# A change to a kernel

A Trainium2 kernel in Tile. Each change is traced through the code before it is run; then its result is given, and at the end why.

## The inputs

From the reference program:

~~~python
kernel_name = 'mk_gnn_preln_d1_gnn_r8_e49cb8'
_drawn_inputs = setup_inputs
def setup_inputs(seed: int=0):
    np.random.seed(seed)
    _w = jnp.asarray
    def _rec_inputs():
        import jax
        import jax.numpy as jnp
        _gk = jax.random.key(seed)
        x = -0.0003713 + 1 * jax.random.normal(jax.random.fold_in(_gk, 1), (6250, 256), jnp.float32)
        src = jax.random.randint(jax.random.fold_in(_gk, 2), (100000,), 0, 6250, jnp.int32)
        dst = jax.random.randint(jax.random.fold_in(_gk, 3), (100000,), 0, 6250, jnp.int32)
        _o = jnp.argsort(dst, stable=True)
        src = src[_o]
        dst = dst[_o]
        return (x, src, dst)
    x, src, dst = _rec_inputs()
    def _L0_gnn_setup():
        import jax, jax.numpy as jnp
        import numpy as np
        N = 6250
        E = 100000
        C = 256
        NOUT = 64
        NL = 4
        def _glorot(key, shape):
            fan_in, fan_out = (shape[-2], shape[-1])
            lim = np.sqrt(6.0 / (fan_in + fan_out)).astype(np.float32)
            return jax.random.uniform(key, shape, jnp.float32, -lim, lim)
        key = jax.random.key(seed)
        ks = jax.random.split(key, 16)
        inp = {'x': jax.random.normal(ks[0], (N, C), jnp.float32), 'src': jax.random.randint(ks[1], (E,), 0, N, jnp.int32), 'dst': jax.random.randint(ks[2], (E,), 0, N, jnp.int32), 'W1s': _glorot(ks[3], (NL - 1, C, C)), 'b1s': jax.random.normal(ks[4], (NL - 1, C), jnp.float32) * 0.01, 'W2s': _glorot(ks[5], (NL - 1, C, C)), 'b2s': jax.random.normal(ks[6], (NL - 1, C), jnp.float32) * 0.01, 'W3s': _glorot(ks[7], (NL - 1, C, C)), 'b3s': jax.random.normal(ks[8], (NL - 1, C), jnp.float32) * 0.01, 'cW1': _glorot(ks[9], (C, C)), 'cb1': jax.random.normal(ks[10], (C,), jnp.float32) * 0.01, 'cW2': _glorot(ks[11], (C, NOUT)), 'cb2': jax.random.normal(ks[12], (NOUT,), jnp.float32) * 0.01, 'cW3': _glorot(ks[13], (NOUT, C)), 'cb3': jax.random.normal(ks[14], (C,), jnp.float32) * 0.01}
        return inp
    _L0_gnn_all = _L0_gnn_setup()
    _L0_gnn_in = {k: v for k, v in _L0_gnn_all.items() if k in ('W1s', 'b1s', 'W2s', 'b2s', 'W3s', 'b3s', 'cW1', 'cb1', 'cW2', 'cb2', 'cW3', 'cb3')}
    del _L0_gnn_all
    return {'x': x, 'src': src, 'dst': dst, 'L0_gnn_W1s': _L0_gnn_in['W1s'], 'L0_gnn_b1s': _L0_gnn_in['b1s'], 'L0_gnn_W2s': _L0_gnn_in['W2s'], 'L0_gnn_b2s': _L0_gnn_in['b2s'], 'L0_gnn_W3s': _L0_gnn_in['W3s'], 'L0_gnn_b3s': _L0_gnn_in['b3s'], 'L0_gnn_cW1': _L0_gnn_in['cW1'], 'L0_gnn_cb1': _L0_gnn_in['cb1'], 'L0_gnn_cW2': _L0_gnn_in['cW2'], 'L0_gnn_cb2': _L0_gnn_in['cb2'], 'L0_gnn_cW3': _L0_gnn_in['cW3'], 'L0_gnn_cb3': _L0_gnn_in['cb3']}
def setup_inputs(seed=0):
    import zlib
    import numpy as np
    out = dict(_drawn_inputs(seed))
    spreads = {}
    factors = {'x': 36.531,
     'L0_gnn_b1s': 64.0,
     'L0_gnn_b2s': 39.015,
     'L0_gnn_b3s': 29.823,
     'L0_gnn_cb1': 200.0,
     'L0_gnn_cb2': 200.0,
     'L0_gnn_cb3': 200.0}
    for name, (base, spread) in spreads.items():
        noise = np.random.default_rng([zlib.crc32(name.encode()), seed]).standard_normal(out[name].shape)
        drawn = base * np.exp(spread * noise) if base else spread * noise
        out[name] = jnp.asarray(drawn.astype(out[name].dtype))
    for name, factor in factors.items():
        out[name] = (out[name] * factor).astype(out[name].dtype)
    return out
~~~

## The kernel

This version passes the check below. Parts that the changes do not touch are left out, as marked.

~~~python
import math
from contextlib import ExitStack
import concourse.bass as bass
import concourse.tile as tile
from concourse import mybir
from concourse.masks import make_identity
from concourse._compat import with_exitstack
F32 = mybir.dt.float32
I32 = mybir.dt.int32
U8 = mybir.dt.uint8
U16 = mybir.dt.uint16
F32R = mybir.dt.float32r
BF16 = mybir.dt.bfloat16
AF = mybir.ActivationFunctionType
OP = mybir.AluOpType
PSUM = bass.MemoryType.PSUM
DRAM = bass.MemoryType.DRAM
P = 128
def reach(edges, nodes, blocks, z=4.0):
    m, f, caps, d = blocks * P, 0.0, [], 0
    up, down = math.log(1.0 / nodes), math.log(1.0 - 1.0 / nodes)
    for d in range(64):
        f = min(1.0, f + math.exp(math.lgamma(edges + 1) - math.lgamma(d + 1)
                                  - math.lgamma(edges - d + 1) + d * up + (edges - d) * down))
        while len(caps) < blocks and m * f - z * math.sqrt(m * f * (1.0 - f)) >= P * (len(caps) + 1):
            caps.append(d)
# ... lines 27 to 48 left out
):
    nc = tc.nc
    N, C = x.shape
    (E,) = src.shape
    NLAYER = W1s.shape[0]
    NOUT = cW2.shape[1]
    EPS = 1e-5
    KC = C // P
# ... lines 57 to 64 left out
    GN = 4
# ... lines 66 to 81 left out
    slots = dram.tile([P * NSLOT, 1], I32, name="slots")
# ... lines 83 to 85 left out
    def rows_io(ap, t0, n, sb, load):
        whole = n if t0 + n < NT or LAST == P else n - 1
        got = []
        if whole:
            d = ap[t0 * P:(t0 + whole) * P, :].rearrange("(t p) c -> p t c", p=P)
            s = sb[:, :whole, :]
            got.append(nc.sync.dma_start(out=s if load else d, in_=d if load else s))
        if whole < n:
            d = ap[(t0 + whole) * P:N, :]
            s = sb[:LAST, whole, :]
            got.append(nc.sync.dma_start(out=s if load else d, in_=d if load else s))
        return got
    def load_x(pool, t0, n):
        xt = pool.tile([P, GN, C], F32, name="xt", bufs=3)
        if t0 + n == NT and LAST < P:
            nc.vector.memset(xt[:, n - 1, :], 0.0)
        rows_io(x, t0, n, xt, True)
        return xt
    acc3 = acc.rearrange("p (t c) -> p t c", c=C)
    def norm_relu(pool):
        for t0, n in groups:
            xt = load_x(pool, t0, n)
            for i in range(n):
                stats = pool.tile([P, nc.vector.BN_STATS_DIM], F32, name="stats")
                nc.vector.bn_stats(stats, xt[:, i, :])
# ... lines 111 to 117 left out
                nc.vector.tensor_scalar(h, xt[:, i, :], mv[:, 0:1], rstd[:, 0:1],
# ... lines 119 to 121 left out
    with tc.tile_pool(name="prep", bufs=1) as prep, tc.tile_pool(
# ... lines 123 to 125 left out
    ) as pps, tc.tile_pool(name="prep_ps1", bufs=1, space=PSUM) as pps1:
# ... lines 127 to 160 left out
        before = prep.tile([P, P], F32, name="before")
        nc.vector.tensor_scalar(before, before_i, 0.0, None, op0=OP.is_gt)
# ... lines 163 to 175 left out
        tiles = prep.tile([P, NB], F32, name="tiles")
# ... lines 177 to 183 left out
        nc.tensor.matmul(prior, before, cnt, start=True, stop=True)
# ... lines 185 to 194 left out
        first = prep.tile([P, 1], F32, name="first")
        nc.vector.tensor_copy(first[:NB], start_t[:NB])
        begun = prep.tile([P, NSLOT], F32, name="begun")
        nc.vector.tensor_scalar(begun[:NT], iota_t[:NT], first[:NT, 0:1], None, op0=OP.is_ge)
        for s in range(0, NSLOT, 512):
            w = min(512, NSLOT - s)
            row = pps1.tile([1, 512], F32, name="row")
            nc.tensor.matmul(row[:, :w], ones[:NT, :1], begun[:NT, s:s + w], start=True, stop=True)
            nc.vector.tensor_scalar(off[:, s:s + w], row[:, :w], -1.0, float(C),
# ... lines 204 to 211 left out
        slot = prep.tile([P, EC], I32, name="slot")
# ... lines 213 to 215 left out
        nc.vector.tensor_scalar(slot, slot, 7, None, op0=OP.arith_shift_right)
        addr = prep.tile([P, EC], I32, name="addr")
        nc.vector.scalar_tensor_tensor(addr, lane, float(NSLOT), slot, op0=OP.mult, op1=OP.add)
        scatters = []
        for c in range(EC):
# ... lines 221 to 228 left out
            scatters.append(st.ins)
        norm_relu(norm)
        held = prep.tile([P, NSLOT], I32, name="held")
        ld = nc.sync.dma_start(out=held, in_=slots.rearrange("(p t) one -> p (t one)", p=P))
        for st in scatters:
            tc.add_manual_dep(
                ld.ins, st.name,
                mybir.DependencyInfo(mybir.DependencyClass.Sync, mybir.DependencyReason.DATA),
                reason="the scatters don't wait for each other",
            )
        nc.vector.tensor_scalar(idx, held, 7, None, op0=OP.arith_shift_right)
# ... lines 240 to 242 left out
    wpool = ctx.enter_context(tc.tile_pool(name="weights", bufs=1))
# ... lines 244 to 261 left out
    for l in range(NLAYER):
        layers.append((
# ... lines 264 to 271 left out
    work = ctx.enter_context(tc.tile_pool(name="work", bufs=2))
# ... lines 273 to 276 left out
    def aggregate(table):
        rows, hot, at = {}, {}, {}
# ... lines 279 to 286 left out
        with tc.manual_schedule(engines={mybir.EngineType.DVE}):
            for j in range(AHEAD):
                ready(j)
            for j in range(NTILE):
                if j % GR == 0:
                    _, at = nc.values_load_multi_w_load_instructions(
# ... lines 293 to 312 left out
    def mlp(weights, mid, table):
        w1, b1, w2, b2, w3, b3 = weights
        for t0, n in groups:
# ... lines 316 to 325 left out
            if table is None:
                xt = load_x(work, t0, n)
                nc.gpsimd.tensor_tensor(xt[:, :n, :], xt[:, :n, :],
                                        b3[:, None, :].to_broadcast([P, n, C]), OP.add)
                o = work.tile([P, GN, C], F32, name="o")
            for i in range(0, n, 2):
                m = min(2, n - i)
                ps = ps_m.tile([P, 2, C], F32, name="ps")
                for q in range(m):
                    cols = slice((i + q) * P, (i + q + 1) * P)
                    if table is None:
                        nc.tensor.matmul(ps[:, q, :], h2[:mid, 0, cols], w3, start=True, stop=True)
                    else:
                        for c in range(KC):
                            nc.tensor.matmul(ps[:, q, :], h2[:, c, cols], w3[:, c, :],
                                             start=(c == 0), stop=(c == KC - 1))
                if table is None:
                    nc.vector.tensor_tensor(o[:, i:i + m, :], ps[:, :m, :], xt[:, i:i + m, :], OP.add)
                else:
                    nc.vector.tensor_tensor(acc3[:, t0 + i:t0 + i + m, :], ps[:, :m, :],
                                            b3[:, None, :].to_broadcast([P, m, C]), OP.add)
# ... lines 347 to 384 left out
):
    nc = tc.nc
    N, C = x.shape
    (E,) = src.shape
    NLAYER = W1s.shape[0]
    NOUT = cW2.shape[1]
    EPS = 1e-5
    KC = C // P
# ... lines 393 to 396 left out
    GSUB = 64 // GD
# ... lines 398 to 401 left out
    W = 512
# ... lines 403 to 424 left out
    KS = [sum(n for _, n in g) for g in nodes_of]
# ... lines 426 to 469 left out
    mats = [dram.tile([P, n, NT * P], U8, name=f"mat{p}")
            for p, n in enumerate([4] * (BUILT // 4) + [BUILT % 4] * (BUILT % 4 > 0))]
    def rows_io(ap, t0, n, sb, load):
        whole = n if t0 + n < NT or LAST == P else n - 1
        got = []
        if whole:
            d = ap[t0 * P:(t0 + whole) * P, :].rearrange("(t p) c -> p t c", p=P)
            s = sb[:, :whole, :]
            got.append(nc.sync.dma_start(out=s if load else d, in_=d if load else s))
        if whole < n:
            for r0, r1 in ((0, LAST // 16 * 16), (LAST // 16 * 16, LAST)):
                d = ap[(t0 + whole) * P + r0:(t0 + whole) * P + r1, :]
                s = sb[r0:r1, whole, :]
                got.append(nc.sync.dma_start(out=s if load else d, in_=d if load else s))
# ... lines 484 to 492 left out
    def wrote(key, ins, scattered=False):
        for name, alone in written.setdefault(key, []):
            if scattered or alone:
                tc.declare_no_dep(ins.ins, name, reason="each row is written once")
        written[key].append((ins.ins.name, scattered))
# ... lines 498 to 506 left out
    def load_w(name, ap, pool, queue, **kw):
        k = ap.shape[0] // P
        w = pool.tile([P, k, ap.shape[1]], F32, name=name, **kw)
        queue.dma_start(out=w, in_=ap.rearrange("(k p) n -> p k n", p=P))
# ... lines 511 to 533 left out
    def fused(pool, w3_aps, w1_aps):
        loaded = []
        def load(l):
            if l < NLAYER:
                loaded.append((load_w("w3", w3_aps[l], pool, nc.scalar, bufs=2),
# ... lines 539 to 542 left out
        for l in range(NLAYER):
            w3, w1 = loaded[l]
            w3t = pool.tile([P, KC, C], F32, name="w3t", bufs=1)
            for k in range(KC):
                ps = ps_m.tile([P, W], F32, name="ps")
                for i in range(KC):
                    nc.tensor.transpose(ps[:, i * P:(i + 1) * P], w3[:, i, k * P:(k + 1) * P],
# ... lines 550 to 552 left out
            nc.gpsimd.tensor_copy(b3b, b3[l][:, :, None].to_broadcast([P, KC, P]))
# ... lines 554 to 566 left out
    def after(ins, reason, what=None):
# ... lines 568 to 575 left out
    def ask(n):
        for _ in range(min(n, len(asks))):
# ... lines 578 to 583 left out
    def look(pool):
        firsts_i = pool.tile([1, EB], I32, name="near_i", bufs=1)
        with nc.allow_non_contiguous_dma(reason="each tile's first destination"):
            nc.sync.dma_start(out=firsts_i, in_=bass.AP(tensor=dst.tensor, offset=dst.offset,
                                                        ap=[[0, 1], [P, EB]]))
        FAR = 1 << 20
# ... lines 590 to 625 left out
        at = pool.tile([P, 1], F32, name="at_f", bufs=1)
# ... lines 627 to 660 left out
        first = pool.tile([P, GSUB + 1], F32, name="first", bufs=1)
        nc.vector.tensor_scalar(first[:NSUB], less[:NSUB], at[:NSUB, 0:1], None, op0=OP.add)
        starts = pool.tile([NSUB, GSUB], I32, name="starts", bufs=1)
        nc.vector.tensor_scalar(starts, first[:NSUB, :GSUB], float(E - P), None, op0=OP.min)
        wd = pool.tile([P, GSUB, P], I32, name="wd", bufs=1)
        for q in range(GSUB):
            asks.append((wd[:NSUB, q, :], starts[:, q:q + 1]))
# ... lines 668 to 670 left out
        nc.vector.tensor_copy(whole[:NSUB], first[:NSUB, 0:1].to_broadcast([NSUB, P]))
# ... lines 672 to 676 left out
        for q0 in range(0, GSUB, H):
# ... lines 678 to 684 left out
            nc.vector.tensor_tensor(r[:NSUB], hi[:NSUB],
                                    node[:NSUB, cut, None].to_broadcast([NSUB, H, P]), OP.subtract)
# ... lines 687 to 725 left out
        nc.vector.scalar_tensor_tensor(wrong[:NSUB, 2:3], first[:NSUB, GSUB:], float(E),
# ... lines 727 to 745 left out
    def ranking(pool):
# ... lines 747 to 750 left out
        nc.gpsimd.tensor_copy(what[:, :, 0], place[:, 0:1].to_broadcast([P, NS]))
# ... lines 752 to 759 left out
        row = pool.tile([P, 2], F32, name="row", bufs=1)
        nc.vector.memset(row[:, 0:1], 0.0)
        for t in range(1, GD):
            nc.vector.tensor_scalar(row[:, 1:2], place, float(SUB * t), float(P - 1), op0=OP.is_ge,
                                    op1=OP.mult)
            nc.vector.tensor_tensor(row[:, 0:1], row[:, 0:1], row[:, 1:2], OP.add)
        nc.vector.tensor_scalar(row[:, 1:2], row[:, 0:1], 0.0, None, op0=OP.is_gt)
# ... lines 767 to 769 left out
        nc.vector.tensor_scalar(lag, lag, row[:, 0:1], None, op0=OP.add)
        this = pool.tile([P, P], F32, name="f", bufs=1)
        nc.vector.tensor_scalar(this, lag, 0.0, None, op0=OP.is_equal)
        nc.vector.tensor_scalar(lag, lag, -1.0, row[:, 1:2], op0=OP.is_equal, op1=OP.mult)
# ... lines 774 to 802 left out
        for d in range(2):
            hot = pool.tile([P, D2, NS], BF16, name=("f", "hi")[d], bufs=1)
            nc.vector.tensor_tensor(hot, deg[:, None, :].to_broadcast([P, D2, NS]),
                                    colf[:, d * D2:(d + 1) * D2, None].to_broadcast([P, D2, NS]),
                                    OP.is_equal)
            hots.append(hot)
# ... lines 809 to 811 left out
        at = pool.tile([P, NS], I32, name="at_i", bufs=1)
# ... lines 813 to 815 left out
        last = pool.tile([P, 1], F32, name="at_f", bufs=1)
        runs, pss = [], []
        def counts(d):
            for left in (one_b, upon):
# ... lines 820 to 822 left out
                pss.append(ps)
        counts(0)
        yield
        for d in range(2):
            run = pool.tile([P, D2, NS], F32, name=("rel", "near")[d], bufs=1)
            runs.append(run)
            flat = run.rearrange("p d g -> p (d g)")
            nc.vector.tensor_tensor_scan(flat, one_f[:, 0:1].to_broadcast([P, D2 * NS]),
                                         pss[2 * d][:, :D2 * NS], 0.0 if d == 0 else last[:, 0:1],
                                         op0=OP.mult, op1=OP.add)
            if d == 0:
                nc.vector.tensor_copy(last, flat[:, D2 * NS - 1:])
# ... lines 835 to 854 left out
    def normed(pool, ps_t, ps_z):
# ... lines 856 to 862 left out
        def load(t0):
# ... lines 864 to 867 left out
            for got in rows_io(x, t0, n, xs[t0], True):
                if t0 == 2 * G:
                    after(got, "the near edges come first", landed)
        def moments(s):
# ... lines 872 to 878 left out
            if (i0 + n) % G == 0 or i0 + n == NT:
# ... lines 880 to 883 left out
                stds.append((s, t0, m, std))
        def settle(s):
            while stds and stds[0][0] <= s:
                _, t0, m, std = stds.pop(0)
# ... lines 888 to 957 left out
    with tc.manual_schedule():
        with tc.tile_pool(name="prep", bufs=2) as prep, tc.tile_pool(
            name="ps_t", bufs=2, space=PSUM
        ) as ps_t, tc.tile_pool(name="ps_z", bufs=2, space=PSUM) as ps_z:
# ... lines 962 to 994 left out
            for h, _ in enumerate(rows, 4 * NLAYER):
# ... lines 996 to 1005 left out
        work = ctx.enter_context(tc.tile_pool(name="work", bufs=1))
        mat = {}
        weights = {}
        def load_weights(l):
            w2 = load_w("w2", W2s[l] if l < NLAYER else cW2, work, nc.sync)
            if l < NLAYER:
                w3 = work.tile([P, KC + 1, C], F32, name="w3")
                nc.sync.dma_start(out=w3.rearrange("p k c -> p (k c)"), in_=w31d[l])
            else:
                w3 = late.tile([2 * NOUT, C], F32, name="cw3", bufs=1)
                for o in (0, NOUT):
                    nc.sync.dma_start(out=w3[o:o + NOUT], in_=cW3)
                row = late.tile([P, C], F32, name="cb3r", bufs=1)
                nc.sync.dma_start(out=row, in_=bass.AP(tensor=cb3.tensor, offset=cb3.offset,
                                                       ap=[[0, P], [1, C]]))
                w3 = (w3, row)
            weights[l] = w2, w3
        batches = []
        for slot in range(BUILT):
# ... lines 1025 to 1027 left out
            if slot == TOP:
                batches.append((slot, None, 1, GSUB - BATCH))
        hot = {}
        pairs = {}
        def pair(hots, k):
            if k < len(batches):
                slot, s, half, q0 = batches[k]
                if s is None:
                    pairs[slot, 2] = hots.tile([P, 3, BATCH, 2], BF16, name="more", bufs=1)
                    nc.vector.tensor_copy(pairs[slot, 2], extra[:, :, :, None].to_broadcast(
                        [P, 3, BATCH, 2]))
                elif q0 == 0:
                    pairs[slot, half] = hots.tile([P, 3, GSUB, 2], BF16, name="pairs", bufs=3)
                    nc.scalar.copy(pairs[slot, half],
                                   clT[:, :, :, s, None].to_broadcast([P, 3, GSUB, 2]))
        def compare(o, values, which, op):
# ... lines 1044 to 1048 left out
            else:
                values = values.rearrange("p (n t) -> p n t", t=2)[:, None, :, :].to_broadcast(shape)
            nc.vector.tensor_tensor(o, values, which[:, :, None, :].to_broadcast(shape), op)
# ... lines 1052 to 1057 left out
        def low_hot(hots, k):
            if k < len(batches):
# ... lines 1060 to 1063 left out
                hot[k].append(lo)
# ... lines 1065 to 1073 left out
        def build(hots, ats, ps_b):
# ... lines 1075 to 1079 left out
            for k, (slot, s, half, q0) in enumerate(batches):
                if half == 0 and q0 == 0:
                    at = own_at[0] = ats.tile([P, NT, P], U8, name="at", bufs=2)
                more = k + 1 < len(batches) and batches[k + 1][1] is None
                sets = [hot.pop(k)] if held is None else [held, hot.pop(k)]
# ... lines 1085 to 1089 left out
                if more:
                    held = sets[0]
# ... lines 1092 to 1094 left out
                for m in range(BATCH):
                    for i, (hi, lo) in enumerate(sets):
                        mm = nc.tensor.matmul(bp[:, m * HW:(m + 1) * HW], lo[:, m, :], hi[:, m, :],
                                              start=(i == 0), stop=(i == len(sets) - 1))
                passed(SLOW if now[0] < PRE else BUILD * len(sets), mm)
# ... lines 1100 to 1123 left out
            at = chunks.tile([P, 4, CH * P], U8, name="at", bufs=5)
# ... lines 1125 to 1131 left out
        due, jobs, now, free = [], [], [0], [0]
        def later(n, fn):
            due.append((now[0] + n, fn))
        def job(first, last, fn):
            jobs.append((now[0] + first, now[0] + last, fn))
        queue = []
        def step(visit):
            g = queue[0]
            first, last = g["first"], g["last"]
            if now[0] < max(first, free[0]) or not (
                    visit or last <= now[0] or any(o["hurry"] for o in queue)):
                return
            g["steps"].pop(0)()
            free[0] = now[0] + (2 if g["hurry"] else 4)
            if g["steps"]:
                g["first"], g["last"] = now[0] + g["far"], now[0] + g["far"] + SPAN
            else:
                queue.pop(0)
        def tick(layer):
            now[0] += 1
            run = [f for t, f in due if t <= now[0]]
            due[:] = [(t, f) for t, f in due if t > now[0]]
# ... lines 1154 to 1156 left out
            for task in list(jobs):
                first, last, fn = task
                if first <= now[0] and (visit or last <= now[0]):
                    jobs.remove(task)
                    fn()
            if queue:
# ... lines 1163 to 1167 left out
        def split(j, m, z):
            nc.scalar.copy(XY[:, j:j + m, :C], z[:, :m, :])
            later(1, lambda: nc.vector.tensor_tensor(XY[:, j:j + m, C:], z[:, :m, :],
                                                     XY[:, j:j + m, :C].bitcast(F32), OP.subtract))
        def reload(l, j):
            if (l, j) in used and (l, j) in kept and l < NLAYER:
                wanted.append((l, j))
                bring()
        def bring():
            while wanted and lent[0] < BACK:
# ... lines 1178 to 1187 left out
                        for name in spread.get(l, ()):
                            tc.declare_no_dep(g.ins, name, reason="other rows are read")
                        waits(g, lies[l, j], "these rows were stored before")
                def back(j=j, z=z):
                    split(j, 1, z)
                    later(1, given)
                later(5, back)
        def given():
            lent[0] -= 1
            bring()
        first_x = {}
        def ask_first():
            assert not lent[0] and not wanted
            b0, n = panels[NLAYER][-1]
            for kind, b in [("s", 0)] + seq[b0:b0 + n]:
                z = first_x[kind, b] = work.tile([P, 1, C], F32, name="back", bufs=BACK)
                if kind == "s":
                    got = nc.gpsimd.indirect_dma_start(
                        out=z[:, 0, :], out_offset=None, in_=x[:, :],
                        in_offset=bass.IndirectOffsetOnAxis(ap=ids[:, b:b + 1], axis=0))
                    after(got, "rows are asked for evenly over a layer")
                else:
                    rows_io(x, b, 1, z, True)
                later(12, lambda z=z: nc.vector.tensor_tensor(
                    z[:, 0, :], z[:, 0, :], weights[NLAYER][1][1], OP.add))
        def mlp(l, blocks, h1, hurry, far):
            n = len(blocks)
            w = n * P
            end = l == NLAYER
            soon = 1 if hurry else 2
            h2, xts = [], []
            key = f"table{l + 1}"
            def runs_of(i, m):
                part = [(i + q, 1, *blocks[i + q]) for q in range(m)]
                if m == 2 and part[0][2] == "u" and part[1][2:] == ("u", part[0][3] + 1):
                    return [(i, 2, "u", part[0][3])]
                return part
            def second(i):
                if i == 0:
                    h2.append(work.tile([P, KC, W], F32, name="h2"))
                ps = ps_m.tile([P, W], F32, name="ps")
                for c in range(KC):
                    mm = nc.tensor.matmul(ps[:, :w], weights[l][0][:, c, i * P:(i + 1) * P],
                                          h1[:, c, :w], start=(c == 0), stop=(c == KC - 1))
                    passed(w * FULL32, mm)
                later(soon, lambda: nc.scalar.activation(h2[0][:, i, :w], ps[:, :w], AF.Relu,
                                                         bias=b2[l][:, i:i + 1]))
            front = -(-n // 2)
            def head_second():
                h2.append(work.tile([P, KC, W], F32, name="h2"))
                ps = ps_m.tile([P, W], F32, name="ps")
                halves = [(o, f, m) for o, f, m in ((0, 0, front), (NOUT, front, n - front)) if m]
                for c in range(KC):
                    for o, f, m in halves:
                        mm = nc.tensor.matmul(ps[o:o + NOUT, :m * P], weights[l][0][:, c, :],
                                              h1[:, c, f * P:(f + m) * P], start=(c == 0),
                                              stop=(c == KC - 1))
                    passed(front * P * FULL32, mm)
                def act():
                    for p1, c0, c1 in ((P, 0, n - front), (NOUT, n - front, front)):
                        if c1 > c0:
                            nc.scalar.activation(h2[0][:p1, 0, c0 * P:c1 * P],
                                                 ps[:p1, c0 * P:c1 * P], AF.Relu,
                                                 bias=b2[l][:p1, 0:1])
                later(soon, act)
            def head_rows():
                if hurry:
                    return
                for o, f, m in ((0, 0, front), (NOUT, front, n - front)):
                    if not m:
                        continue
                    xt = late.tile([P, 2, C], F32, name="xt", bufs=4)
                    for i, k, kind, b in runs_of(f, m):
                        if kind == "s":
                            got = nc.gpsimd.indirect_dma_start(
                                out=xt[:, i - f, :], out_offset=None, in_=x[:, :],
                                in_offset=bass.IndirectOffsetOnAxis(ap=ids[:, b:b + 1], axis=0))
                            after(got, "rows are asked for evenly over a layer")
                        else:
                            if b + k == NT and LAST < P:
# ... lines 1268 to 1282 stand in the diff
                        if q < m:
                            mm = nc.tensor.matmul(ps[:, q * C:(q + 1) * C],
                                                  h2[0][o:o + NOUT, 0, q * P:(q + 1) * P],
                                                  w3[o:o + NOUT, :], start=True, stop=True)
                    passed(C * FULL32, mm)
                def give(f, m, z):
                    for i, k, kind, b in runs_of(f, m):
                        if kind == "s":
                            place_rows("out", out[:, :], b, z[:, i - f, :])
                        else:
                            for got in rows_io(out, b, k, z[:, i - f:i - f + k, :], False):
                                wrote("out", got)
                def ended(f, m, ps, z, xt):
                    if not hurry:
                        nc.vector.tensor_tensor(z[:, :m, :],
                                                ps[:, :m * C].rearrange("p (q c) -> p q c", c=C),
                                                xt[:, :m, :], OP.add)
                        return
                    for q in range(m):
                        nc.vector.tensor_tensor(z[:, q, :], ps[:, q * C:(q + 1) * C],
                                                first_x[blocks[f + q]][:, 0, :], OP.add)
                for k, ((o, f, m), ps) in enumerate(zip(sets, pss)):
                    z = work.tile([P, 2, C], F32, name="zz", bufs=3)
                    xt = None if hurry else xts[k]
                    later(soon, lambda f=f, m=m, ps=ps, z=z, xt=xt: ended(f, m, ps, z, xt))
                    later(soon + 1, lambda f=f, m=m, z=z: give(f, m, z))
            def third(i):
                m = min(2, n - i)
                w3 = weights[l][1]
                ps = ps_m.tile([P, W], F32, name="ps")
                for q in range(m):
                    nodes = slice((i + q) * P, (i + q + 1) * P)
                    o = ps[:, q * C:(q + 1) * C]
                    for c in range(KC):
                        mm = nc.tensor.matmul(o, h2[0][:, c, nodes], w3[:, c, :],
                                              start=(c == 0), stop=(c == KC - 1))
                    passed(KC * C * FULL32, mm)
                v = ps[:, :m * C].rearrange("p (q c) -> p q c", c=C)
                z = work.tile([P, 2, C], F32, name="zz", bufs=3)
                later(soon, lambda: nc.vector.tensor_tensor(
                    z[:, :m, :], v, w3[:, KC:, :].to_broadcast([P, m, C]), OP.add))
                def store():
                    for i0, k, kind, b in runs_of(i, m):
                        rows = z[:, i0 - i:i0 - i + k, :]
                        if kind == "s":
                            place_rows(key, tables[l + 1][:, :], b, rows[:, 0, :])
                            spread.setdefault(l, []).append(written[key][-1][0])
                            if b < KS[l + 1]:
                                nc.sync.dma_start(out=owns[l + 1][b * P:(b + 1) * P, :],
                                                  in_=rows[:, 0, :])
                            placed[l] += 1
                            fresh = range(NS) if placed[l] == NS else ()
                        else:
                            got = rows_io(tables[l + 1], b, k, rows, False)
                            for g in got:
                                wrote(key, g)
                            fresh = range(b, b + k)
                            lies.update({(l, j): [g.ins.name for g in got] for j in fresh})
                        kept.update((l, j) for j in fresh)
                        if kind == "u" and all((l, j) in used for j in fresh):
                            split(b, k, rows)
                        else:
                            for j in fresh:
                                reload(l, j)
                    stored[l] += m
                    if stored[l] == NT:
                        layers[l + 1].begin()
                        later(1, lambda: load_weights(l + 1))
                later(2 * soon - 1, store)
            def seconds():
                passed(BURST)
                if end:
                    head_rows()
                    head_second()
                    return
                for i in range(KC):
                    second(i)
            def thirds():
                passed(BURST)
                if end:
                    head_third()
                    return
# ... lines 1365 to 1373 stand in the diff
                self.first, self.turn = None, None
                self.blocks = [(b, n, i) for b, n in nodes_of[l] for i in range(n)]
                self.order, self.acts, self.upto = [], [], []
                for g, (b, _, i) in enumerate(self.blocks):
                    k, r = len(self.order), caps[b + i] + (l == 0)
                    self.order += [(g, c) for c in range(r)]
                    self.acts += [(k + min(c + 2, r) - 1, self.pair, (g, c, r))
                                  for c in range(0, r, 2)]
                    self.acts.append((k + r - 1, self.whole, (g, r)))
                    self.upto.append(len(self.order))
                self.rows, self.own = {}, {}
            def ready(self):
                if self.first is None or not self.acts:
                    return False
                return now[0] >= ends[self.l] - 2 or clock[0] >= self.first + self.acts[0][0] * self.pace
            def meets(self):
                return False
            def begin(self):
                self.first = clock[0] + LAG
                self.pace = (begun[self.l] + work_of(self.l) - CLOSE - self.first) / len(self.order)
            def flow(self):
                if self.first is not None:
                    self.send(int((clock[0] - self.first + LAG) / self.pace) + 1)
            def send(self, upto):
                if self.l == 0:
                    upto = min(upto, self.upto[self.listed - 1])
                while self.sent < min(upto, len(self.order)):
                    g, c = self.order[self.sent]
                    b = self.blocks[g][0] + self.blocks[g][2]
                    if c % 2 == 0:
                        t = gath.tile([P, 2, C], F32, name="rows")
                    else:
                        t = self.rows[g, c - 1]
                    self.rows[g, c] = t
                    if c < caps[b]:
                        o = starts_of[b] + c
                        at = idxN[:, o:o + 1]
                    else:
                        at = ids[:, b:b + 1]
                    got = nc.gpsimd.indirect_dma_start(
                        out=t[:, c % 2, :], out_offset=None, in_=tables[self.l][:, :],
                        in_offset=bass.IndirectOffsetOnAxis(ap=at, axis=0),
                    )
                    if self.sent == 0 and self.l:
                        waits(got, [name for name, _ in written[f"table{self.l}"]], "rows are placed one by one")
                    after(got, "rows are asked for evenly over a layer")
                    placing[0] = False
                    self.sent += 1
            def advance(self):
                if self.first is None:
                    return
                self.flow()
                while self.ready():
                    k, fn, args = self.acts[0]
                    if self.l == 0 and args[0] >= self.listed:
                        return
                    self.acts.pop(0)
                    self.send(k + 1)
                    fn(*args)
            def fetch_own(self, g):
                if self.l and g < len(self.blocks):
                    b = self.blocks[g][0] + self.blocks[g][2]
                    self.own[g] = work.tile([P, C], F32, name="u", bufs=2)
                    nc.sync.dma_start(out=self.own[g], in_=owns[self.l][b * P:(b + 1) * P, :])
            def pair(self, g, c, r):
                rows = self.rows.pop((g, c))
                if c == 0:
                    nc.scalar.copy(sums, rows.rearrange("p h c -> p (h c)"))
                    if g == 0:
                        self.fetch_own(0)
                elif c + 1 < r:
                    nc.vector.tensor_tensor(sums, sums, rows.rearrange("p h c -> p (h c)"), OP.add)
                else:
                    nc.vector.tensor_tensor(sums[:, :C], sums[:, :C], rows[:, 0, :], OP.add)
                if c == 4:
                    if self.turn in jobs:
                        jobs.remove(self.turn)
                        self.turn[2]()
                    self.fetch_own(g + 1)
            def whole(self, g, r):
# ... lines 1454 to 1463 left out
            def finish(self, b, n, g, u):
                def turn():
# ... lines 1466 to 1480 left out
                    if g == n - 1:
                        mlp(self.l, [("s", b + q) for q in range(n)], h1, b == 0, far)
                far = FAR - 2 if b == self.blocks[-2][0] else FAR
                if b == 0:
                    later(2, turn)
                else:
                    job(far - 4, far - 4 + SPAN, turn)
                    self.turn = jobs[-1]
        def listed(pool, ps_b):
            pieces, G4 = [], NS // 6
            for g0 in range(0, NS, G4):
                lane = pool.tile([P, G4, P], BF16, name="lane", bufs=2)
                nc.vector.tensor_tensor(lane, lanes[:, None, :].to_broadcast([P, G4, P]),
                                        goal[:, 0, g0:g0 + G4, None].to_broadcast([P, G4, P]),
                                        OP.is_equal)
                block = pool.tile([P, G4, NS], BF16, name="block", bufs=2)
                nc.vector.tensor_tensor(block, lanes[:, None, :NS].to_broadcast([P, G4, NS]),
                                        goal[:, 1, g0:g0 + G4, None].to_broadcast([P, G4, NS]),
# ... lines 1499 to 1501 left out
                nc.vector.tensor_tensor(moved, block[:, :, None, :].to_broadcast(shape),
                                        what[:, g0:g0 + G4, :, None].to_broadcast(shape), OP.mult)
                pieces.append((g0, lane, moved))
                for _ in range(3 if g0 == 0 else 2):
# ... lines 1506 to 1517 left out
            at = pool.tile([P, NS], I32, name="at")
# ... lines 1519 to 1534 left out
            for _ in range(7):
                yield
            for b0, n in nodes_of[0]:
                r, o = wide_of[b0], starts_of[b0]
                shape = [P, n, r]
                some = pool.tile(shape, F32, name="some", bufs=1)
                nc.vector.tensor_tensor(some, colf[:, None, :r].to_broadcast(shape),
                                        got[:, 2, b0:b0 + n, None].to_broadcast(shape), OP.is_lt)
# ... lines 1543 to 1550 left out
                for _ in range(5):
# ... lines 1552 to 1563 left out
            nc.vector.tensor_copy(extra[:, 1], spot[:, 4:5].to_broadcast([P, BATCH]))
# ... lines 1565 to 1581 left out
            for j, b in enumerate(high):
# ... lines 1583 to 1585 left out
                for _ in range(4):
                    yield
            for _ in range(4):
                yield
            for b in high:
                cuts = [(0, SLOTS - 1, 0)] + [(SLOTS - 1, SLOTS, SLOTS)] * (b == NS - 1)
                m = sum(n for _, n, _ in cuts)
# ... lines 1593 to 1596 left out
                far = both[:, 2]
                nc.vector.tensor_scalar(far[:, :m], colf[:, :m], got[:, 2, b:b + 1], 1024.0,
                                        op0=OP.is_ge, op1=OP.mult)
                for e, n, o in cuts:
                    nc.vector.scalar_tensor_tensor(both[:, 1, o:o + n], hi[:, e:e + n], float(-P),
                                                   edges[:, e:e + n], op0=OP.mult, op1=OP.add)
                    nc.vector.tensor_tensor(both[:, 0, o:o + n], hi[:, e:e + n], far[:, e:e + n],
# ... lines 1604 to 1624 left out
                nc.vector.tensor_copy(weigh[:, :, c:c + 2],
                                      spot[:, 4:5, None].to_broadcast([P, GSUB, 2]))
# ... lines 1627 to 1634 left out
        last = [len(panels[l]) - 1 for l in range(NLAYER + 1)]
        units = [(0, -1, j) for j in range(PRE)] + [
            (l, p, j) for l in range(NLAYER + 1) for p in range(last[l] + 1) for j in range(NT)]
# ... lines 1638 to 1640 left out
        FAR, SPAN = 7, 6
        ends = [PRE + NT * sum(k + 1 for k in last[:l + 1]) for l in range(NLAYER + 1)]
        layers = [ByNode(l) for l in range(NLAYER + 1)]
        ready, ring = [PRE], {}
        def work_of(l):
            t = sum(n for _, n in panels[l]) * P * NT * 2 * KC * COLS
# ... lines 1647 to 1649 left out
            t += 2 * (len(nodes_of[l]) + last[l]) * BURST
# ... lines 1651 to 1682 left out
        def product(l, p, ps_a, beside):
# ... lines 1684 to 1688 left out
            agg = [ps_a.tile([P, W], F32, name="agg") for _ in range(KC)]
            for i, j in enumerate(ORDER):
                u = now[0]
# ... lines 1692 to 1709 left out
                if p == last[l]:
# ... lines 1711 to 1713 left out
            hurry = p == last[l]
            for c in range(KC):
                if hurry and c:
# ... lines 1717 to 1721 left out
            mlp(l, seq[b0:b0 + n], h1, hurry, FAR)
# ... lines 1723 to 1728 left out
        for p in range(last[0] + 1):
            u1, g1 = p * NT + NT - 2 * CH - 3, total if p == last[0] else yields(
                sum(n for _, n in early[:p + 2]))
# ... lines 1732 to 1734 left out
        goals = goals + [total] * (NT * (last[0] + 1) - u0)
# ... lines 1736 to 1743 left out
        ) as ps_a, tc.tile_pool(name="ps_b", bufs=2, space=PSUM) as ps_b:
# ... lines 1745 to 1747 left out
            while now[0] < PRE:
# ... lines 1749 to 1754 left out
                    at = chunks.tile([P, 4, CH * P], U8, name="at", bufs=5)
                    nc.sync.dma_start(out=at[:, :FIRST - 1, :], in_=mats[0][:, :FIRST - 1, :CH * P])
                if built[0] == UNITS * FIRST:
                    mat[0, 0] = [(at[:, :FIRST - 1, j * P:(j + 1) * P], own_at[0][:, j, :])
                                 for j in range(CH)]
                    for _ in range(2):
                        fetch(0, 0)
            for p in range(last[0] + 1):
# ... lines 1763 to 1765 left out
        late = ctx.enter_context(tc.tile_pool(name="late", bufs=1))
# ... lines 1767 to 1769 left out
        for l in range(1, NLAYER + 1):
            for p in range(last[l] + 1):
                product(l, p, ps_a, None)
        while due or jobs or queue:
            tick(layers[NLAYER])
            layers[NLAYER].advance()
    given_out.extend(name for name, _ in written["out"])
# ... lines 1777 to 1810 left out
def kernel(**inputs):
# ... lines 1812 to 1816 left out
    for name in _INS:
        a = _np.ascontiguousarray(inputs[name])
        arrays[f"in_{name}_dram"] = a
        args.append(nc.dram_tensor(f"in_{name}_dram", a.shape, mybir.dt.from_np(a.dtype), kind="ExternalInput").ap())
    shape, dtype = _OUT
    args.append(nc.dram_tensor("out_0_dram", shape, mybir.dt.from_np(_np.dtype(dtype)), kind="ExternalOutput").ap())
# ... lines 1823 to 1826 left out
~~~

## The check

Each version is built for the chip and then run in the instruction-level simulator with its race detector on. The run must end, and the outputs must be finite and agree with the reference within bounds. A version can fail by a data race, a semaphore race, a deadlock, NaN or inf, wrong values, a read of memory that it has not written, or a refusal by the build. The simulator fills memory that was never written with NaN and refuses most reads of bytes that still belong to an earlier tile. Tile gives a tile its slot at its first write; tiles of one tag take their slots in the order in which the code first writes them, while other ready work may be reordered; a deadlock over slots is found when the kernel is built. The race detector takes semaphore waits and drains, with what follows from them, as order. Queue order serves between TensorE's matmuls and transposes, except in the row-tile case below; on another engine it does not order a compute instruction's write after an earlier compute instruction's read, whatever the distance. It also counts as data races, when nothing orders them, two engines on one PSUM bank and 32-partition quadrant, reads included; two matmuls from different row tiles of one tiling mode into one bank and quadrant; and two Pool instructions in which different Q7 cores both read or both write the same 16 partitions, the cores being counted from each operand's start partition. A wait on an engine's compute instruction covers its earlier compute instructions. Most reads of SBUF or PSUM bytes last written under another tensor's name are refused, padding included.

## Change 1, to the kernel above

~~~diff
--- before.py
+++ after.py
@@ -1268,15 +1268,14 @@
                                 nc.vector.memset(xt[:, i - f + k - 1, :], 0.0)
                             rows_io(x, b, k, xt[:, i - f:i - f + k, :], True)
                     xts.append(xt)
+                    later(far - 1, lambda xt=xt, m=m: nc.vector.tensor_tensor(
+                        xt[:, :m, :], xt[:, :m, :],
+                        weights[l][1][1][:, None, :].to_broadcast([P, m, C]), OP.add))
             def head_third():
-                w3, row = weights[l][1]
+                w3 = weights[l][1][0]
                 sets = [(o, f, m) for o, f, m in ((0, 0, front), (NOUT, front, n - front)) if m]
                 pss = []
-                for k, (o, f, m) in enumerate(sets):
-                    if not hurry:
-                        xt = xts[k]
-                        nc.vector.tensor_tensor(xt[:, :m, :], xt[:, :m, :],
-                                                row[:, None, :].to_broadcast([P, m, C]), OP.add)
+                for _ in sets:
                     pss.append(ps_m.tile([P, W], F32, name="ps"))
                 for q in range(front):
                     for (o, f, m), ps in zip(sets, pss):
@@ -1365,9 +1364,9 @@
                 for i in range(0, n, 2):
                     third(i)
             wait = 1 if hurry else far - 2
-            queue.append(dict(steps=[seconds, thirds], first=now[0] + wait,
-                              last=now[0] + wait + (0 if hurry else SPAN),
-                              far=2 if hurry else far, hurry=hurry))
+            queue.append(dict(
+                steps=[seconds, thirds], first=now[0] + wait,
+                last=now[0] + wait + (0 if hurry else SPAN), far=2 if hurry else far, hurry=hurry))
         class ByNode:
             def __init__(self, l):
                 self.l, self.sent, self.listed = l, 0, 0
~~~

### Trace

1. Hunks in order.
   - Hunk 1a: in `head_rows`, after `xts.append(xt)`, a deferred VectorE add is registered: `xt[:, :m, :] += row`, with `row` spelled `weights[l][1][1]`, due `far - 1` ticks later. It touches tag "xt" (pool `late`, bufs=4, [P, 2, C] F32) and "cb3r" (bufs=1).
   - Hunk 1b: in `head_third`, `w3, row = weights[l][1]` becomes `w3 = weights[l][1][0]`. The loop over `sets` no longer adds; it only allocates the "ps" PSUM tiles.
   - Hunk 2: `queue.append(dict(...))` is re-wrapped, to be checked key by key.

2. Hunk 2. Old keys: `steps=[seconds, thirds]`, `first=now[0] + wait`, `last=now[0] + wait + (0 if hurry else SPAN)`, `far=2 if hurry else far`, `hurry=hurry`. The new keys are the same five with the same expressions. The change is layout alone.

3. Names in the new lambda. `xt=xt, m=m` are bound as defaults, so the second trip of the `(o, f, m)` loop cannot replace the first trip's tile. `l` and `far` are parameters of `mlp(l, blocks, h1, hurry, far)`, one frame per call, and `head_rows` assigns neither. `later(n, fn)` stores `(now[0] + n, fn)`, and the existing deferred lambdas with defaults are called the same way, without arguments. For an empty second group (n = 1: front = 1, n - front = 0), `continue` precedes both the append and the new line, so `xts` still has one entry per member of `sets`.

4. Is the add before the read of `xt` in program order? `seconds` runs at some tick T by `g["steps"].pop(0)()`; `head_rows` registers the add for T + far - 1. Then `step` sets `g["first"] = now[0] + g["far"]`, with `g["far"]` equal to `far` when not hurry. The guard `if now[0] < max(first, free[0])` returns for any earlier tick, even when another entry has `hurry`, since the `or any(o["hurry"] ...)` part only waives `last`.
   - far = FAR = 7: add at T + 6, `thirds` at T + 7 or later, `ended` at T + 9 or later because soon = 2.
   - far = FAR - 2 = 5: add at T + 4, `thirds` at T + 5 or later, `ended` at T + 7 or later.
   
   `tick` collects `run = [f for t, f in due if t <= now[0]]` right after the increment. The calling lines are left out, but a margin of three ticks separates add and `ended`, so their place within one tick does not decide it. The add comes first.

5. Is the add after the writes of `xt`? The writers are in `head_rows` itself: `nc.vector.memset` for the short last block, the `indirect_dma_start` for kind "s", and `rows_io(x, ...)` for kind "u". All are issued at T, before the add at T + 4 at the least. Tile records the read after write on `xt` and gives the add its waits on those DMAs. The removed add read the same tile and took waits of the same kind; they now belong to the moved instruction. `ended` follows the add on the same tensor and is ordered after it by Tile's tracking, so the VectorE hazard of an unguarded same-engine read-after-write, which the Trainium skill describes on its VectorE page, is covered by a generated semaphore.

6. Unwritten bytes. For m blocks, `runs_of(f, m)` covers indices f to f + m - 1, so `xt[:, :m, :]` is written: "s" blocks by a gather into all of `xt[:, i - f, :]`, full "u" blocks by a whole-tile DMA, the last one by memset plus `rows_io`. With N = 6250 and P = 128, NT = 49 and LAST = 6250 - 48*128 = 106, so partitions 106 to 127 of the last block depend on the memset; the diff's context shows it writing zero over all partitions of `xt[:, i - f + k - 1, :]`. When m = 1 the second half of the tile is unwritten, and the add reads only `:1`. Nothing unwritten enters.

7. The row. `weights[l] = w2, w3` with `w3 = (w3, row)` for l = NLAYER, so `[1][1]` is `row`, [P, C], filled by a DMA with ap `[[0, P], [1, C]]`. Is it present by T + 4? At T, `head_second` already indexes `weights[l][0]`, and the dictionary entry is made only after both tiles have had their DMAs issued. The hurry path's existing add uses the same index. Written, under its own name, before the first read.

8. Operands. `xt[:, :m, :]` and `row[:, None, :].to_broadcast([P, m, C])` are SBUF F32 starting at partition 0, output SBUF F32. Both inputs start in the same quadrant, so the VectorE hang condition for inputs in different quadrants does not apply. No PSUM operand is involved.

9. The hurry path. `if hurry: return` stands first in `head_rows`, so no add is registered and `xts` stays empty. In `head_third` the old guard `if not hurry` vanished together with the add. `xt = None if hurry else xts[k]` remains, and `ended` takes `first_x[...]`, whose rows get the bias by `later(12, ...)`. The bias is therefore added exactly once on either path: not doubled for non-hurry since the old add is gone, not lost for hurry.

10. Leftover uses. After `head_third`'s change, the printed remainder uses `w3[o:o + NOUT, :]`, `sets`, `pss`, `h2`, `z`, `xts[k]`. `row` does not reappear. The allocation loop `for _ in sets` yields one `ps` per set as before, in the same order, and the matmuls' banks are untouched.

11. Slots and deadlock. Could the earlier VectorE add wait on a load that waits on a later instruction? Each non-hurry `mlp` takes at most two "xt" slots of four. The queue handles only `queue[0]`, and after `thirds` `free[0] = now[0] + 4`, while `ended` runs soon = 2 ticks after `thirds`. So the previous group's readers are issued before the next group's `seconds` writes. A load waiting for a slot waits on a VectorE `ended` that stands earlier in the VectorE order than the new add. The gather's `after(got, ...)` refers to an instruction that must already exist; its body is partly left out, but its call is unchanged. Waits thus run backward in program order, and the manual schedule keeps that order per engine. Standing earlier in the VectorE queue can cost stall time, not a cycle.

12. Drain at the end. The final `while due or jobs or queue: tick(...)` empties `due`, so no add can be dropped, and the add is due before its own `thirds` anyway.

13. Weighing. No fault was found. The riskiest new access is the deferred add on `xt`, since it must fall between the loads and `ended`; `g["first"], g["last"] = now[0] + g["far"], ...` together with the `now[0] < max(first, free[0])` guard closes it. The floating-point sum order is unchanged: x plus bias, then plus the product. The forecast is that the version passes.

Verdict before the run: it passes the check (chance of passing: 95 in 100).

### Result

The version passed the check.

## Why change 1 passed

A near version deadlocked:

~~~text
DeadlockException: Deadlock detected!
Tile h2_21970 (needed by I-21981, InstActivation from kernel.py::1249) is waiting for a slot of tag 'h2' (without tag= or offset=, a tile's tag is its name) of pool 'work' (bufs=1); all of that tag's slots are held by h2_21936.
If the tiles on a line above must be live at the same time, raise bufs= for their tag or give some of them another tag.
  line 1822, in kernel: with tile.TileContext(nc) as tc:
~~~

From that version to this one:

~~~diff
--- before.py
+++ after.py
@@ -1365,5 +1365,5 @@
                     third(i)
             wait = 1 if hurry else far - 2
-            queue.insert(0 if hurry and end else len(queue), dict(
+            queue.append(dict(
                 steps=[seconds, thirds], first=now[0] + wait,
                 last=now[0] + wait + (0 if hurry else SPAN), far=2 if hurry else far, hurry=hurry))
~~~

The easiest place to break is the one slot of tag "h2": `work` has `bufs=1`, and each group takes it at the activation issued after its `seconds` step and gives it back only when its `thirds` matmuls have read it. What keeps this right is `queue.append(dict(`. `step` serves only `queue[0]` and pops an entry when its steps run out, so an older group's `thirds` is always issued before a newer group's `seconds`.

The near version used `queue.insert(0 if hurry and end else len(queue), dict(`. In the head, a hurry group could then go in front of an entry whose `seconds` had run and whose `thirds` had not. Its activation I-21981 needs h2_21970 while h2_21936 holds the only slot, as the message says. Likely the older `head_third` matmuls, which would release h2_21936, stand on TensorE behind the new group's `head_third` matmuls, and those wait for that activation. The rule is in the code (`bufs=1`, `queue[0]`) and the message.

The moved add stays between load and use: it comes due at T + far - 1, `thirds` at T + far or later, and `ended` two ticks after that.

The trace in hindsight. The forecast was right. Step 4 decided the moved add: recounted, T + 6 against `ended` at T + 9 for far = 7, and T + 4 against T + 7 for far = 5. Steps 2 and 11 hold the queue facts, the unchanged `append` and "The queue handles only queue[0]", but step 11 applies them to "xt" alone; the single "h2" slot, where the near version failed, was not examined. Steps 3 and 4 lean on the left-out lines of `tick` that call the deferred functions, and step 11 on the partly left-out `after`. The result settles those for the build and the simulator; nothing was run on a chip.

To carry over. When a change touches how staged work enters a queue, check that a later entry cannot start its first step while an earlier one still holds a `bufs=1` tile that only its second step releases. For an operation moved into a deferred call, count its due tick against the load and the first reader.
